# A change to a kernel

A Trainium2 kernel in raw Bass. Each change is traced through the code before it is run; then its result is given, and at the end why.

## The inputs

The reference program's inputs, by name, type and shape:

~~~text
x: float32 [8, 100, 512]
ctx_2048: float32 [8, 361, 512]
itok_BxS_0_1023: int32 [8, 100]
mask_BxS2_ik0: int32 [8, 361]
mask_BxS2_ff1: float32 [8, 361]
L0_xattn_W_kvc: float32 [512, 128]
L0_xattn_W_dq: float32 [512, 192]
L0_xattn_W_uq: float32 [192, 2048]
L0_xattn_W_qr: float32 [192, 1024]
L0_xattn_W_uk: float32 [128, 2048]
L0_xattn_W_kr: float32 [128, 64]
L0_xattn_W_uv: float32 [128, 2048]
L0_xattn_W_o: float32 [2048, 512]
L0_ffn_router_w: float32 [512, 8]
L0_ffn_gate_up_w: float32 [8, 512, 512]
L0_ffn_down_w: float32 [8, 256, 512]
L0_ffn_shared_gate_w: float32 [512, 256]
L0_ffn_shared_up_w: float32 [512, 256]
L0_ffn_shared_down_w: float32 [256, 512]
L1_xattn_Wq: float32 [512, 512]
L1_xattn_bq: float32 [512]
L1_xattn_Wk: float32 [512, 512]
L1_xattn_bk: float32 [512]
L1_xattn_Wv: float32 [512, 512]
L1_xattn_bv: float32 [512]
L1_xattn_Wo: float32 [512, 512]
L1_xattn_bo: float32 [512]
L1_xattn_ln_gamma: float32 [512]
L1_xattn_ln_beta: float32 [512]
L1_xattn_residual_scale: float32 []
L1_ffn_w1: float32 [2048, 512]
L1_ffn_w2: float32 [512, 2048]
L2_xattn_Wq: float32 [512, 512]
L2_xattn_bq: float32 [512]
L2_xattn_Wk: float32 [512, 512]
L2_xattn_bk: float32 [512]
L2_xattn_Wv: float32 [512, 512]
L2_xattn_bv: float32 [512]
L2_xattn_Wo: float32 [512, 512]
L2_xattn_bo: float32 [512]
L2_ffn_w_gate_up: float32 [4096, 512]
L2_ffn_w_down: float32 [512, 2048]
L3_xattn_Wq: float32 [512, 512]
L3_xattn_bq: float32 [512]
L3_xattn_Wk: float32 [512, 512]
L3_xattn_bk: float32 [512]
L3_xattn_Wv: float32 [512, 512]
L3_xattn_bv: float32 [512]
L3_xattn_Wqf: float32 [64, 32]
L3_xattn_Wkf: float32 [64, 32]
L3_xattn_Wo: float32 [512, 512]
L3_xattn_bo: float32 [512]
L3_ffn_topk_idx: int32 [2, 256, 4]
L3_ffn_topk_weight: float32 [2, 256, 4]
L3_ffn_gate_weight: float32 [16, 352, 512]
L3_ffn_up_weight: float32 [16, 352, 512]
L3_ffn_down_weight: float32 [16, 512, 352]
~~~

## The kernel

This version passes the check below. Parts that the changes do not touch are left out, as marked.

~~~python
from contextlib import ExitStack
import concourse.bass as bass
import numpy as np
from concourse import mybir
ALU = mybir.AluOpType
ACT = mybir.ActivationFunctionType
AX = mybir.AxisListType
F32 = mybir.dt.float32
F32R = mybir.dt.float32r
BF16 = mybir.dt.bfloat16
I32 = mybir.dt.int32
P = 128
D = 512
KD = D // P
B, S = 8, 100
T = B * S
HALF = T // 2
# ... lines 18 to 20 left out
class Core:
    SHARED, SET_SIZES = 39, (68, 45)
    def __init__(self, nc, ctx, stages):
        self.nc, self.ctx, self.sems = nc, ctx, {}
        self.holders = [nc.alloc_semaphore(name=f"held_{n}") for n in range(self.SHARED + sum(self.SET_SIZES))]
# ... lines 26 to 29 left out
    def sem(self, name):
        if name not in self.sems:
            owner = name.split("_")[0] if name.split("_")[0] in self.stages else "shared"
            n, size = self.used[owner], self.SHARED
            self.used[owner] += 1
            if owner != "shared":
                parity = self.stages[owner] % 2
                size, at = self.SET_SIZES[parity], self.first_of(parity) + n
            else:
                at = n
            assert n < size, f"too many semaphores for {owner}"
            number = self.holders[at].num
            self.nc.release_semaphore(self.holders[at])
            self.sems[name] = self.holders[at] = self.nc.alloc_semaphore(name=name, num=number)
        return self.sems[name]
# ... lines 45 to 61 left out
def wait(engine, semaphore, value):
    if isinstance(value, int) and value <= 0:
        return
    engine.wait_ge(semaphore, value)
def product(pe, outs, weight_hi, weight_lo, moving, first, last):
    n = len(outs)
    for i in range(n):
        pe.matmul(outs[i], weight_hi, moving[i][0], start=first, stop=False)
        pe.matmul(outs[i], weight_hi, moving[i][1], start=False, stop=False)
    for i in range(n):
        mm = pe.matmul(outs[i], weight_lo, moving[i][0], start=False, stop=last)
    return mm
# ... lines 74 to 77 left out
        self.before, self.groups_before = number * B, number * (B // self.GROUP)
# ... lines 79 to 100 left out
    def deviation(self, act, g):
        c, cut = self.c, slice(g * self.GROUP, (g + 1) * self.GROUP)
        act.wait_ge(c.sem("ln_moments"), self.before + (g + 1) * self.GROUP)
        act.activation(c.ln_std[0:S, cut], c.ln_moments[0:S, cut, 1], ACT.Sqrt, bias=c.eps[0:S, 0:1]).then_inc(
            c.sem("ln_std"), 1)
# ... lines 106 to 112 left out
    def normalise(self, act, b):
        c = self.c
        act.wait_ge(c.sem("ln_shift"), self.groups_before + b // self.GROUP + 1)
        if b >= self.ring and self.last_rows is None:
            act.wait_ge(c.sem("ln_back"), self.backs_before + b - self.ring + 1)
        c.apart(act)
        act.activation(self.row(b), self.bank(b)[0:S, :], ACT.Identity, bias=c.ln_shift[0:S, b:b + 1],
                       scale=c.ln_inverse[0:S, b:b + 1]).then_inc(c.sem("ln_rows"), 1)
    def back(self, pe, b):
        c = self.c
        pe.wait_ge(c.sem("ln_rows"), self.before + b + 1)
        for k in range(KD):
            mm = pe.transpose(self.bank(b)[:, k * S:(k + 1) * S], self.row(b)[:, k * P:(k + 1) * P], c.identity[0:S, 0:S])
        mm.then_inc(c.sem("ln_back"), 1)
    def high(self, act, b):
        c = self.c
        act.wait_ge(c.sem("ln_back"), self.backs_before + b + 1)
        act.activation(c.xn_hi[:, :, b * S:(b + 1) * S], self.bank(b)[:, 0:KD * S].rearrange("p (k s) -> p k s", k=KD),
                       ACT.Copy).then_inc(c.sem("ln_xn_hi"), 1)
    def low(self, dve, b):
        c = self.c
        dve.wait_ge(c.sem("ln_xn_hi"), self.splits_before + b + 1)
        dve.tensor_tensor(c.xn_lo[:, :, b * S:(b + 1) * S], self.bank(b)[:, 0:KD * S].rearrange("p (k s) -> p k s", k=KD),
                          c.xn_hi[:, :, b * S:(b + 1) * S], ALU.subtract).then_inc(c.sem("ln_xn_lo"), 1)
    def wait_low(self, pe, batches):
        pe.wait_ge(self.c.sem("ln_xn_lo"), self.splits_before + batches)
    def root_table(self, act):
        act.wait_ge(self.c.sem("constants"), 2)
        act.activation(self.c.ln_spare[:, 0:1], self.c.eps[:, 0:1], ACT.Sqrt)
def wait_for_input(c, pe, st, batches=B):
    st.norm.wait_low(pe, min(batches, st.norm.batches))
# ... lines 144 to 150 left out
def half_back(n, pe, h):
    for b in half(n, h):
        n.back(pe, b)
# ... lines 154 to 165 left out
def half_act(n, act, h, between=None):
    if not n.split:
        return half_rows(n, act, h)
    pairs = half(n, h)[::2]
    for b in pairs:
        n.deviation(act, b // 2)
        if b > pairs[0]:
            n.high(act, b - 2)
            n.high(act, b - 1)
            if between:
                between()
        n.normalise(act, b)
        n.normalise(act, b + 1)
    n.high(act, pairs[-1])
    n.high(act, pairs[-1] + 1)
# ... lines 181 to 207 left out
    def __init__(self, name, index, chunks, blocks, tokens, scale, slabs_at, experts=0):
# ... lines 209 to 211 left out
        self.slabs_at, self.experts = slabs_at, experts
# ... lines 213 to 471 left out
    first = 1 if st.scale != "none" else 0
# ... lines 473 to 538 left out
class RoutedFfn(Ffn):
    ROUTED, TOP = 8, 2
    INNER, SLAB = 256, 3072
    TILES, ROWS = 20, 3
    ROUND = 1.5 * 2.0 ** 23
    def s(self, name):
        return self.c.sem(f"{self.name}_{name}")
# ... lines 546 to 565 left out
        at = np.cumsum([0, *widths])
# ... lines 567 to 603 left out
        at = self.slabs_at + 6 * e
# ... lines 605 to 608 left out
        at = self.slabs_at + 6 * self.ROUTED
# ... lines 610 to 780 left out
        before = None
# ... lines 782 to 851 left out
        e, step = self.ROUTED, self.s("ranking")
# ... lines 853 to 878 left out
        g, k, e, step = B, self.TOP, self.ROUTED, self.s("ranking")
# ... lines 880 to 935 left out
        e, t, step, done = self.ROUTED, self.TILES, self.s("ranking"), self.s("tables")
# ... lines 937 to 955 left out
    def dve(self, c, dve):
# ... lines 957 to 987 left out
        def sums(h):
            dve.wait_ge(self.s(f"sum_landed{h}"), 32)
            for x in range(2):
                first, second = (self.sum[:, k, 4 * h + 2 * x:4 * h + 2 * x + 2, :] for k in range(2))
# ... lines 992 to 1003 left out
class ChosenFfn:
    NAMES, TILES, PLACES = 4, 31, 32
# ... lines 1006 to 1012 left out
        self.slabs_at, self.experts = slabs_at, experts
        self.groups, self.slabs_each = tokens // P, 3 * blocks
    def s(self, name):
        return self.c.sem(f"{self.name}_{name}")
# ... lines 1017 to 1032 left out
        at = np.cumsum([0, e, P, self.PLACES, g, 1, P])
# ... lines 1034 to 1057 left out
        sp.dma_start(self.constants[:, :], c.a["places"]).then_inc(c.sem("names_landed"), 16)
# ... lines 1059 to 1065 left out
        g, k, e, step = self.groups, self.NAMES, self.experts, c.sem("places")
# ... lines 1067 to 1087 left out
        g, e, step, bank = self.groups, self.experts, c.sem("places"), c.psum[:, 7, :]
# ... lines 1089 to 1101 left out
    def early_places(self, c, dve):
        g, k, e, step = self.groups, self.NAMES, self.experts, c.sem("places")
        flat, tiles = self.products, self.PLACES
# ... lines 1105 to 1152 left out
        dve.wait_ge(step, 29)
# ... lines 1154 to 1161 stand in the diff
        hits, ids = self.tile_values[:, :, 0, :], self.tile_values[:, :, 1, :]
        dve.tensor_tensor(hits, self.own_tile[:, :].unsqueeze(2).broadcast_to([P, n, tiles]),
                          self.tile_ids.unsqueeze(1).broadcast_to([P, n, tiles]), ALU.is_equal).then_inc(step, 1)
        dve.wait_ge(step, 31)
        dve.tensor_tensor(hits, hits, self.counts_once[:, :].unsqueeze(2).broadcast_to([P, n, tiles]), ALU.mult).then_inc(
# ... lines 1167 to 1170 left out
                              ALU.mult).then_inc(c.sem("table_parts"), 1)
# ... lines 1172 to 1177 stand in the diff
        dve.tensor_scalar(self.rows_f[:, :], bank[:, tiles:2 * tiles], 0.5, self.beyond, ALU.is_lt, ALU.mult).then_inc(step, 1)
        dve.wait_ge(step, 33)
        dve.scalar_tensor_tensor(self.rows_f[:, :], bank[:, tiles:2 * tiles], -1.0, self.rows_f[:, :], ALU.add,
# ... lines 1181 to 1184 left out
        dve.tensor_tensor(over, self.ends[:, :].unsqueeze(1).broadcast_to([P, tiles, e]),
                          self.tile_ids.unsqueeze(2).broadcast_to([P, tiles, e]), ALU.is_le).then_inc(step, 1)
# ... lines 1187 to 1193 left out
    def table_pe(self, c, pe):
        n, tiles = self.groups * self.NAMES, self.PLACES
        pe.wait_ge(c.sem("table_parts"), 2 + self.groups)
        for x in range(n):
            mm = pe.matmul(c.psum[:, 5, 0:2 * tiles], self.lane_hits[:, x, :],
                           self.tile_values[:, x, :, :].rearrange("p x t -> p (x t)"), start=x == 0, stop=x == n - 1)
        mm.then_inc(c.sem("table_units"), 1)
# ... lines 1201 to 1203 left out
    def load_gate_up(self, c, sp, t, at):
# ... lines 1205 to 1207 left out
        sp.dma_start(self.gate_up[:, q, 0:wide * 512].rearrange("p (a n) -> p a n", a=wide),
                     c.slabs[bass.DynSlice(at, wide), :, :].rearrange("a p n -> p a n")).then_inc(landed, 16)
        sp.dma_start(self.gate_up[:, q, wide * 512:wide * 512 + left],
                     c.slabs[bass.DynSlice(at + wide, 1), :, 0:left].rearrange("a p n -> p (a n)")).then_inc(landed, 16)
# ... lines 1212 to 1381 left out
class Attention:
# ... lines 1383 to 1390 left out
        self.places = ([self.K_AT + j for j in range(4)] + [self.V_AT + j for j in range(4)]
                       + [self.Q_AT + j for j in range(4)] + [self.Q_AT + j for j in range(4)])
# ... lines 1393 to 1396 left out
        self.w_hi, self.w_lo = (c.sb(own, n + x, [P, 12, 512], F32R) for x in ("_w_hi", "_w_lo"))
        self.out_raw = c.sb(own, n + "_out_raw", [P, 2, 512])
        self.ctx_hi, self.ctx_lo = (c.sb(own, n + x, [P, 2, KD, CP], F32R) for x in ("_ctx_hi", "_ctx_lo"))
# ... lines 1400 to 1403 left out
        self.ctx_raw = c.sb(own, n + "_ctx_raw", [P, KD, CP])
# ... lines 1405 to 1418 left out
    def s(self, name):
        return self.c.sem(f"{self.name}_{name}")
# ... lines 1421 to 1428 left out
    def slab(self, c, sp, i):
        sp.dma_start(self.raw(i), c.slabs[self.slabs_at + i, :, :]).then_inc(self.landed(i)[0], 16)
# ... lines 1431 to 1437 left out
    def sync(self, c, sp):
# ... lines 1439 to 1451 left out
        def body(b, q, more, two_more):
            if two_more:
                sp.wait_ge(self.s("ctx_split"), b + 2)
                sp.dma_start(self.ctx_raw[:, :, :], c.a["ctx"][bass.DynSlice(b + 2, 1), :, :, :].rearrange(
                    "a p k t -> p (a k) t") if not isinstance(b, int) else c.a["ctx"][b + 2, :, :, :]).then_inc(
                        self.s("ctx_landed"), 16)
            self.sync_batch(c, sp, b)
            if isinstance(b, int) and b == 0:
                for i in (14, 15):
                    sp.wait_ge(self.s("w_split"), i - 1)
                    self.slab(c, sp, i)
# ... lines 1463 to 1475 left out
    def pool(self, c, pool):
# ... lines 1477 to 1483 left out
        def body(b, q, more, two_more):
            if two_more:
                self.split_context(pool, b + 2, q)
            if isinstance(b, int) and b == 0:
                for i in range(13, 16):
                    self.split_weight(pool, i)
# ... lines 1490 to 2030 left out
        def low(m, i):
            dve.wait_ge(self.s("o_hi"), i + 1)
            dve.tensor_tensor(c.xn_lo[:, m, tokens_of(b)], self.o[:, m % 2, :], c.xn_hi[:, m, tokens_of(b)],
                              ALU.subtract).then_inc(self.s("o_lo"), 1)
# ... lines 2035 to 2075 left out
        step = self.s("mask_steps")
# ... lines 2077 to 2163 left out
class LinearAttention(Attention):
    EARLY_UNITS = ()
    EPS = 1e-8
    PAIRS = HEADS // 2
# ... lines 2168 to 2188 left out
        at = 1536 + (m % 2 * 2 + x) * 384
# ... lines 2190 to 2330 left out
        i, step, bank = b * 4 + m, self.s("norm_steps"), 4 + m % 2
# ... lines 2332 to 2346 left out
class BitFfn:
# ... lines 2348 to 2355 left out
    def s(self, name):
        return self.c.sem(f"{self.name}_{name}")
# ... lines 2358 to 2424 left out
    def pe(self, c, pe):
# ... lines 2426 to 2437 left out
        def first():
            turn_x_whole(0)
            pe.wait_ge(self.s("w_whole"), KD)
        def body(i, before, now, after):
# ... lines 2442 to 2487 left out
    def act(self, c, act):
# ... lines 2489 to 2494 left out
        def first():
# ... lines 2496 to 2499 left out
        def body(i, before, now, after):
# ... lines 2501 to 2532 left out
    def dve(self, c, dve):
# ... lines 2534 to 2558 left out
        def body(i, before, now, after):
# ... lines 2560 to 2584 left out
        def first():
# ... lines 2586 to 2608 left out
class LatentAttention:
# ... lines 2610 to 2612 left out
    PAIRS = HEADS // 2
    KVC, KR = 3, 4
    RAW = 3
    FIRST = 4
    LAST = FIRST + 3 * PAIRS
    def __init__(self, name, index, slabs_at):
        self.name, self.index, self.slabs_at = name, index, slabs_at
    def s(self, name):
        return self.c.sem(f"{self.name}_{name}")
    def buffers(self, c, own):
        n, self.c = self.name, c
        self.q_rot = c.sb(own, n + "_q_rot", [P, self.PAIRS, T])
        self.q_latent = c.sb(own, n + "_q_latent", [P, self.HEADS - 4, T])
        self.w_hi, self.w_lo = (c.sb(own, n + x, [P, 5, 512], F32R) for x in ("_w_hi", "_w_lo"))
        self.w_raw = c.sb(own, n + "_w_raw", [P, self.RAW, 512])
# ... lines 2628 to 2631 left out
        with ExitStack() as late:
            self.out_w_hi, self.out_w_lo = (c.sb(late, n + x, [P, 2, 2, D], F32R) for x in ("_out_w_hi", "_out_w_lo"))
            self.o_hi, self.o_lo = (c.sb(late, n + x, [P, 2, 2, T], F32R) for x in ("_o_hi", "_o_lo"))
        for st in c.early:
            st.scratch(self.q_latent[:, 8:12, :].rearrange("p m t -> p (m t)"))
        self.ql_hi, self.ql_lo = (c.sb(own, n + x, [P, self.HEADS, S], F32R) for x in ("_ql_hi", "_ql_lo"))
# ... lines 2638 to 2643 stand in the diff
        self.l_turned = c.sb(own, n + "_l_turned", [P, 2, 3, P])
# ... lines 2645 to 2659 left out
    def q_latent_of(self, c, head):
        if isinstance(head, int):
            return c.xn[:, head, :] if head < 4 else self.q_latent[:, head - 4, :]
        return self.q_latent[:, bass.DynSlice(head - 4, 1), :].rearrange("p a t -> p (a t)")
    def steps(self, engine, body):
        body(0, 0, True)
        body(1, 1, True)
        with engine.Fori(1, self.PAIRS // 2 - 1) as i:
            body(i * 2, 0, True)
            body(i * 2 + 1, 1, True)
        body(self.PAIRS - 2, 0, True)
        body(self.PAIRS - 1, 1, False)
    def slab_landed(self, engine, n, j=0):
        engine.wait_ge(self.s(f"w_landed{n % 3}"), (j + n // 3 + 1) * 16)
# ... lines 2674 to 2677 left out
    def sync(self, c, sp):
        def slab(n, j=0):
            if not isinstance(j, int) or n + 3 * j >= 3:
                sp.wait_ge(self.s("w_split"), j * 3 + n - 2)
# ... lines 2682 to 2693 stand in the diff
                    slab(first + x, j)
            return body
        self.steps(sp, step(self.FIRST))
        sp.wait_ge(self.s("ctx_split"), 1)
        sp.dma_start(self.ctx_raw[:, :, :], c.a["ctx"][1, :, :, :]).then_inc(self.s("ctx_landed"), 16)
        def batch(b, q, more, two_more):
            if two_more:
                sp.wait_ge(self.s("ctx_split"), b + 2)
                sp.dma_start(self.ctx_raw[:, :, :], c.a["ctx"][bass.DynSlice(b + 2, 1), :, :, :].rearrange(
                    "a p k t -> p (a k) t") if not isinstance(b, int) else c.a["ctx"][b + 2, :, :, :]).then_inc(
                        self.s("ctx_landed"), 16)
        batches(sp, batch)
        self.steps(sp, step(self.LAST))
# ... lines 2707 to 2730 stand in the diff
        pool.tensor_copy(self.ids_f[:, :], self.ids[:, :]).then_inc(self.s("ids_f"), 1)
# ... lines 2732 to 2736 left out
        def batch(b, q, more, two_more):
            for m in range(4):
# ... lines 2739 to 2741 left out
                    self.low_latent_queries(c, pool, b + 1, m)
# ... lines 2743 to 2749 stand in the diff
            self.s("ctx_split"), 1)
# ... lines 2751 to 2756 left out
    def make_mask(self, c, pool, b, q):
        out, early, step = self.outside[:, q, :], self.early_enough, self.s("mask_steps")
# ... lines 2759 to 2761 left out
        pool.tensor_scalar(early, self.distance[:, :], 0.0, None, ALU.is_le).then_inc(step, 1)
        pool.tensor_scalar(out, self.distance[:, :], -float(self.LOOKBACK), None, ALU.is_ge).then_inc(step, 1)
        pool.wait_ge(step, b * 3 + 2)
        pool.tensor_tensor(out, out, early, ALU.mult).then_inc(step, 1)
# ... lines 2766 to 2768 left out
    def pe(self, c, pe):
        for b in range(B):
# ... lines 2771 to 2796 stand in the diff
                    at = (x * 2 + k) * P
                    uq = slice(k * P, (k + 1) * P)
                    mm = product(pe, [c.psum[:, 4, at:at + P]], self.w_hi[:, x, uq], self.w_lo[:, x, uq],
                                 [(self.w_hi[:, x, uk], self.w_lo[:, x, uk])], True, True)
            mm.then_inc(self.s("fused_units"), 1)
            pe.wait_ge(self.s("w_split"), j * 3 + self.FIRST + 3)
            wait(pe, self.s("rot_read"), j * 2)
            for x in range(2):
                for k in range(2):
                    w = slice((x * 2 + k) * P, (x * 2 + k + 1) * P)
                    mm = product(pe, [c.psum[:, 2 * x + h, 0:HALF] for h in range(2)], self.w_hi[:, 2, w],
# ... lines 2808 to 2814 stand in the diff
                    wait(pe, self.s("ql_copied"), j * 2)
                for k in range(2):
                    w = slice(k * P, (k + 1) * P)
# ... lines 2818 to 2823 stand in the diff
        for m in range(4):
            self.pe_piece(c, pe, 0, 0, m)
# ... lines 2826 to 2838 stand in the diff
            pe.wait_ge(self.s("out_w_lo"), j + 1)
            pe.wait_ge(self.s("o_lo"), j + 1)
# ... lines 2841 to 2852 left out
        def last_unit(h, m):
            j, u = self.PAIRS - 1, h * KD + m
            pe.wait_ge(self.s("added"), j * 4 + max(u - 3, 0))
            for x in range(2):
                w = slice(m * P, (m + 1) * P)
                mm = product(pe, [c.psum[:, u % 4, 0:HALF]], self.out_w_hi[:, j % 2, x, w], self.out_w_lo[:, j % 2, x, w],
# ... lines 2859 to 2867 stand in the diff
            wait(pe, self.s("l_turned"), b * 2)
# ... lines 2869 to 2906 left out
    def pe_batch(self, c, pe, b, q, more):
        turned = self.turned(c)
        for m in range(4):
            i = b * 4 + m
            wait(pe, self.s("turned_01"), i)
            for pair in range(2):
                pe.wait_ge(self.s("normalised"), i * 4 + 2 * pair + 2)
                for t, (a, z) in enumerate(KEY_TILES):
                    if pair == 0 and t == 2:
                        wait(pe, self.s("o_copied"), i)
# ... lines 2917 to 2922 left out
            if m < 3:
# ... lines 2924 to 2929 stand in the diff
                pe.wait_ge(self.s("l_turned"), b * 2 + 2)
            for t, (a, z) in enumerate(KEY_TILES):
                mm = pe.matmul(c.psum[:, 6, 0:4 * S], self.l_turned[0:z - a, q, t, :], turned[0:z - a, t, :],
# ... lines 2933 to 2953 stand in the diff
                self.s("fused_hi"), 1)
            if more:
                for x in range(3):
                    if x == 2:
                        act.wait_ge(self.s("rot_units"), j * 2 + 2)
                    high(x, self.FIRST + 3 + x, j)
            for x in range(2):
                act.wait_ge(self.s("ql_units"), j * 2 + x + 1)
                act.activation(self.q_latent_of(c, j * 2 + x).rearrange("p (h t) -> p h t", h=2),
                               c.psum[:, 4 + 2 * x:6 + 2 * x, 0:HALF], ACT.Copy).then_inc(self.s("ql_copied"), 1)
# ... lines 2964 to 2970 left out
        act.wait_ge(self.s("ql_copied"), self.HEADS)
# ... lines 2972 to 2974 left out
        batches(act, lambda b, q, more, two_more: self.act_batch(c, act, b, q, more, two_more))
# ... lines 2976 to 2983 stand in the diff
            if not isinstance(j, int) or j:
                act.wait_ge(self.s("out_units"), j * 4)
            if more:
                split_output(j + 1, 1 - q)
# ... lines 2988 to 2997 stand in the diff
    def act_context(self, act, b):
        act.wait_ge(self.s("ctx_landed"), (b + 1) * 16)
        act.wait_ge(self.s("piece0"), b)
        act.activation(self.ctx_hi[:, :, :], self.ctx_raw[:, :, :], ACT.Copy).then_inc(self.s("ctx_hi"), 1)
# ... lines 3002 to 3015 left out
    def queries_of(self, c, b, m):
        t, heads, pairs = tokens_of(b), slice(4 * m, 4 * m + 4), slice(2 * m, 2 * m + 2)
        return [(c.xn[:, :, t] if m == 0 else self.q_latent[:, 4 * m - 4:4 * m, t],
                 self.ql_hi[:, heads, :], self.ql_lo[:, heads, :]),
                (self.q_rot[:, pairs, t], self.qr_hi[:, pairs, :], self.qr_lo[:, pairs, :])]
# ... lines 3021 to 3031 stand in the diff
            act.activation(self.probs[:, g, :], self.probs[:, g, :], ACT.Exp, bias=self.lowest[:, g:g + 1],
                           scale=-1.0, accum_out=self.total[:, g:g + 1]).then_inc(self.s("exps"), 1)
    def act_batch(self, c, act, b, q, more, two_more):
        turned = self.turned(c)
        for m in range(4):
# ... lines 3037 to 3040 left out
            if more:
                act.wait_ge(self.s("s_units"), i * 2 + 2)
                self.act_queries(c, act, b + 1, m)
# ... lines 3044 to 3049 stand in the diff
            c.apart(act)
            act.activation(into, c.psum[:, 6, 0:4 * S].rearrange("p (g s) -> p g s", g=4), ACT.Copy).then_inc(
                self.s("o_copied"), 1)
            if two_more and m == 1:
# ... lines 3054 to 3066 stand in the diff
                              self.qc_hi[:, m, :].rearrange("p (h t) -> p h t", h=2), ALU.subtract).then_inc(
# ... lines 3068 to 3070 left out
        def step(j, q, more):
            dve.wait_ge(self.s("fused_hi"), j + 1)
# ... lines 3073 to 3078 stand in the diff
                for h in range(2):
                    dst = self.rotated(c, x)[:, h * HALF:(h + 1) * HALF].rearrange("p (b s) -> p b s", s=S)
                    ins = dve.tensor_tensor(dst, c.psum[:, 2 * x + h, 0:HALF].rearrange("p (b s) -> p b s", s=S),
                                            table[:, :].unsqueeze(1).broadcast_to([P, HALF // S, S]), ALU.mult)
                    if h == 0:
                        ins.then_inc(self.s("rot_first_half"), 1)
                ins.then_inc(self.s("rot_read"), 1)
            dve.wait_ge(self.s("rot_read"), j * 2 + 2)
            dve.wait_ge(self.s("rot_first_half"), j * 2 + 2)
# ... lines 3088 to 3094 stand in the diff
        for m in range(4):
# ... lines 3096 to 3101 left out
        self.dve_mask(c, dve, 0, 0, 0)
# ... lines 3103 to 3118 stand in the diff
            if not more:
# ... lines 3120 to 3127 left out
        def last_added(h, m):
            j, u = self.PAIRS - 1, h * KD + m
            dve.wait_ge(self.s("out_units"), j * 4 + u + 1)
# ... lines 3131 to 3137 stand in the diff
    def dve_piece(self, c, dve, b, q, m):
        bank = c.psum[:, 7, 0:CP]
        if m == 0:
            dve.wait_ge(self.s("l_hi"), b + 1)
            dve.wait_ge(self.s("latent"), b + 1)
            dve.tensor_tensor(self.l_lo[:, q, :], bank, self.l_hi[:, q, :], ALU.subtract).then_inc(self.s("l_lo"), 1)
# ... lines 3144 to 3158 left out
    def low_rotary_keys(self, dve, b, q):
        dve.wait_ge(self.s("kr_hi"), b + 1)
        dve.tensor_tensor(self.kr_lo[:, q, :], self.k_rot[:, 0, :], self.kr_hi[:, q, :], ALU.subtract).then_inc(
            self.s("kr_lo"), 1)
    def low_latent_queries(self, c, engine, b, m):
        i = b * 4 + m
        whole, high, low = self.queries_of(c, b, m)[0]
        engine.wait_ge(self.s("q_hi"), i * 2 + 1)
        c.apart(engine)
        engine.tensor_tensor(low, whole, high, ALU.subtract).then_inc(self.s("q_split"), 1)
    def low_rotary_queries(self, c, dve, b, m):
        i = b * 4 + m
        whole, high, low = self.queries_of(c, b, m)[1]
# ... lines 3172 to 3194 left out
    def dve_batch(self, c, dve, b, q, more):
        turned = self.turned(c)
        for m in range(4):
# ... lines 3198 to 3209 left out
            if m < 3 or more:
# ... lines 3211 to 3216 stand in the diff
    c.norms = []
    for n, st in enumerate(stages):
        before = stages[n - 1] if n else None
# ... lines 3220 to 3237 left out
def program(nc, a, out, stages):
    with ExitStack() as ctx:
        c = Core(nc, ctx, stages)
        c.a = a
        c.slabs, c.out = a["slabs"], out
        c.psum = ctx.enter_context(nc.psum_tensor("psum", [P, 8, 512], F32))
# ... lines 3244 to 3256 left out
        early = [st for st in stages if isinstance(st, ChosenFfn)]
        c.early = early
        for st in early:
            st.early_buffers(c, ctx)
        with ExitStack() as shared:
            c.xn_hi = c.sb(shared, "xn_hi", [P, KD, T], F32R)
            c.xn_lo = c.sb(shared, "xn_lo", [P, KD, T], F32R)
# ... lines 3264 to 3267 left out
        for st in stages:
# ... lines 3269 to 3335 left out
def tiles(w, rows, cols):
    full = np.zeros((rows * P, cols * P), w.dtype)
    full[:w.shape[0], :w.shape[1]] = w
    return full.reshape(rows, P, cols, P).transpose(0, 2, 1, 3)
def slabs(blocks):
    blocks = np.stack(blocks)
    pad = -len(blocks) % 4
    if pad:
        blocks = np.concatenate([blocks, np.zeros((pad, P, P), blocks.dtype)])
    return blocks.reshape(-1, 4, P, P).transpose(0, 2, 1, 3).reshape(-1, P, 512)
# ... lines 3346 to 3353 left out
        out.append(slabs([d[k, m] for m in range(KD) for k in range(nb)]))
# ... lines 3355 to 3362 left out
def l0f_slabs(i):
    experts = [(w[:, :w.shape[1] // 2], w[:, w.shape[1] // 2:], d)
# ... lines 3365 to 3378 left out
def l0f_arrays(i):
# ... lines 3380 to 3384 left out
    places = [every(np.arange(e)), every(np.arange(P)), every(np.arange(t)), (token + 1).reshape(P, -1),
# ... lines 3386 to 3390 left out
def l3f_arrays(i):
# ... lines 3392 to 3396 left out
    places = np.concatenate([every(np.arange(e)), every(lane), every(np.arange(32)), token + 1, (n + 1 + lane)[:, None],
# ... lines 3398 to 3404 left out
def attention_arrays(i, layer, name, more=()):
# ... lines 3406 to 3429 left out
def bit_arrays(i):
    pieces = [w.T.reshape(-1, P, w.shape[0]).transpose(1, 0, 2).reshape(P, KD, -1).transpose(1, 0, 2)
              for w in (i["L1_ffn_w1"], i["L1_ffn_w2"])]
    return {"bit_w": np.ascontiguousarray(np.concatenate(pieces))}
def l0x_slabs(i):
    kvc, dq = i["L0_xattn_W_kvc"], i["L0_xattn_W_dq"]
# ... lines 3436 to 3445 stand in the diff
            up = tiles(head(uq, h).T, 1, 2)[0]
            out.append(slabs([up[0], up[1], head(uk, h).T]))
# ... lines 3448 to 3464 left out
    at, stages = 0, []
# ... lines 3466 to 3495 left out
~~~

## The check

Each version is built for the chip and then run in the instruction-level simulator with its race detector on. The run must end, and the outputs must be finite and agree with the reference within bounds. A version can fail by a data race, a semaphore race, a deadlock, NaN or inf, wrong values, a read of memory that it has not written, or a refusal by the build. The simulator fills memory that was never written with NaN and refuses most reads of bytes that still belong to an earlier tile. The race detector takes semaphore waits and drains, with what follows from them, as order. Queue order serves between TensorE's matmuls and transposes, except in the row-tile case below; on another engine it does not order a compute instruction's write after an earlier compute instruction's read, whatever the distance. It also counts as data races, when nothing orders them, two engines on one PSUM bank and 32-partition quadrant, reads included; two matmuls from different row tiles of one tiling mode into one bank and quadrant; and two Pool instructions in which different Q7 cores both read or both write the same 16 partitions, the cores being counted from each operand's start partition. A wait on an engine's compute instruction covers its earlier compute instructions. Most reads of SBUF or PSUM bytes last written under another tensor's name are refused, padding included.

## Change 1, to the kernel above

~~~diff
--- before.py
+++ after.py
@@ -1154,8 +1154,8 @@
         dve.scalar_tensor_tensor(self.counts_once[:, :], self.repeated[:, :, :].rearrange("p g k -> p (g k)"), 0.5,
                                  self.counts_once[:, :], ALU.is_lt, ALU.mult).then_inc(step, 1)
         dve.wait_ge(step, 30)
-    def early_tables(self, c, dve):
-        g, k, e, step, tiles = self.groups, self.NAMES, self.experts, c.sem("places"), self.PLACES
+    def early_hits(self, c, dve):
+        g, k, step, tiles = self.groups, self.NAMES, c.sem("places"), self.PLACES
         n = g * k
         dve.tensor_tensor(self.lane_hits, self.own_lane[:, :].unsqueeze(2).broadcast_to([P, n, P]),
                           self.lane_ids.unsqueeze(1).broadcast_to([P, n, P]), ALU.is_equal).then_inc(c.sem("table_parts"), 1)
@@ -1172,6 +1172,8 @@
         dve.wait_ge(c.sem("table_parts"), 1 + g)
         dve.tensor_tensor(hits, hits, self.own_weight[:, :].unsqueeze(2).broadcast_to([P, n, tiles]), ALU.mult).then_inc(
             c.sem("table_parts"), 1)
+    def early_tables(self, c, dve):
+        e, step, tiles = self.experts, c.sem("places"), self.PLACES
         dve.wait_ge(c.sem("table_units"), 1)
         bank = c.psum[:, 5, 0:2 * tiles]
         dve.tensor_copy(self.slot_weights[:, :], bank[:, 0:tiles]).then_inc(c.sem("tables"), 1)
@@ -2638,6 +2640,8 @@
         self.qr_hi, self.qr_lo = (c.sb(own, n + x, [P, self.PAIRS, S], F32R) for x in ("_qr_hi", "_qr_lo"))
         self.ctx_raw = c.sb(own, n + "_ctx_raw", [P, KD, CP])
         self.ctx_hi, self.ctx_lo = (c.sb(own, n + x, [P, KD, CP], F32R) for x in ("_ctx_hi", "_ctx_lo"))
+        self.dq_hi, self.dq_lo = (x[:, :, :].rearrange("p k t -> p (k t)")[:, 0:2 * 512].rearrange("p (m n) -> p m n", m=2)
+                                  for x in (self.ctx_hi, self.ctx_lo))
         self.latent = c.sb(own, n + "_latent", [P, CP])
         self.l_hi, self.l_lo, self.kr_hi, self.kr_lo = (
             c.sb(own, n + x, [P, 2, CP], F32R) for x in ("_l_hi", "_l_lo", "_kr_hi", "_kr_lo"))
@@ -2682,12 +2686,13 @@
             src = (c.slabs[self.slabs_at + n + 3 * j, :, :] if isinstance(j, int) else
                    c.slabs[bass.DynSlice(j * 3 + (self.slabs_at + n), 1), :, :].rearrange("a p n -> p (a n)"))
             sp.dma_start(self.w_raw[:, n % 3, :], src).then_inc(self.s(f"w_landed{n % 3}"), 16)
+        for n in range(3):
+            slab(n)
         sp.dma_start(self.ctx_raw[:, :, :], c.a["ctx"][0, :, :, :]).then_inc(self.s("ctx_landed"), 16)
-        for n in range(self.FIRST):
-            slab(n)
         for name, buffer in (("cos_q", self.cos_q), ("sin_q", self.sin_q), ("cos_k", self.cos_k), ("sin_k", self.sin_k),
                              ("ids", self.ids), ("positions", self.positions)):
             sp.dma_start(buffer[:, :], c.a[name]).then_inc(self.s(name + "_landed"), 16)
+        slab(3)
         def step(first):
             def body(j, q, more):
                 for x in range(3):
@@ -2707,24 +2712,34 @@
     def pool(self, c, pool):
         pool.wait_ge(c.sem("residual_ready"), self.index + 1)
         def low(place, n, j=0):
-            pool.wait_ge(self.s("w_hi"), j * 3 + n + 1)
+            pool.wait_ge(self.s("w_hi"), j * 3 + n - 1)
             pool.tensor_tensor(self.w_lo[:, place, :], self.w_raw[:, n % 3, :], self.w_hi[:, place, :],
                                ALU.subtract).then_inc(self.s("w_split"), 1)
-        pool.wait_ge(self.s("ctx_landed"), 16)
-        pool.tensor_copy(self.ctx_hi[:, :, :], self.ctx_raw[:, :, :]).then_inc(self.s("ctx_hi"), 1)
-        self.context_low(pool, 0)
-        for n, place in ((0, self.KVC), (1, self.KR)):
+        for n in range(2):
+            pool.wait_ge(self.s("w_hi"), n + 1)
+            pool.tensor_tensor(self.dq_lo[:, n, :], self.w_raw[:, n, :], self.dq_hi[:, n, :], ALU.subtract).then_inc(
+                self.s("w_split"), 1)
+        for n, place in ((2, self.KVC), (3, self.KR)):
             self.slab_landed(pool, n)
-            pool.tensor_copy(self.w_hi[:, place, :], self.w_raw[:, n % 3, :]).then_inc(self.s("w_hi"), 1)
-            low(place, n)
-        low(0, 2)
-        low(1, 3)
-        def step(first):
-            def body(j, q, more):
-                for x in range(3):
-                    low(x, first + x, j)
-            return body
-        self.steps(pool, step(self.FIRST))
+            pool.tensor_copy(self.w_hi[:, place, :], self.w_raw[:, n % 3, :]).then_inc(self.s("kv_hi"), 1)
+            pool.wait_ge(self.s("kv_hi"), n - 1)
+            pool.tensor_tensor(self.w_lo[:, place, :], self.w_raw[:, n % 3, :], self.w_hi[:, place, :],
+                               ALU.subtract).then_inc(self.s("w_split"), 1)
+        def step(j, q, more):
+            for x in range(3):
+                low(x, self.FIRST + x, j)
+            if isinstance(j, int) and j == 0:
+                pool.wait_ge(self.s("ctx_landed"), 16)
+                pool.wait_ge(self.s("qc_units"), 2)
+                pool.tensor_copy(self.ctx_hi[:, :, :], self.ctx_raw[:, :, :]).then_inc(self.s("ctx_hi"), 1)
+                self.context_low(pool, 0)
+        def last_step(j, q, more):
+            for x in range(3):
+                n, cols = self.LAST + x, slice(0, 512 if x else 2 * P)
+                pool.wait_ge(self.s("w_hi"), j * 3 + n - 1)
+                pool.tensor_tensor(self.last_place(self.w_lo, q, x), self.w_raw[:, n % 3, cols],
+                                   self.last_place(self.w_hi, q, x), ALU.subtract).then_inc(self.s("w_split"), 1)
+        self.steps(pool, step)
         pool.wait_ge(self.s("ql_units"), self.HEADS)
         pool.wait_ge(self.s("ids_landed"), 16)
         pool.wait_ge(self.s("positions_landed"), 16)
@@ -2743,7 +2758,9 @@
                 if m == 1 and two_more:
                     self.context_low(pool, b + 2)
         batches(pool, batch)
-        self.steps(pool, step(self.LAST))
+        self.steps(pool, last_step)
+    def last_place(self, w, q, x):
+        return w[:, x + 2 * q, :] if x else w[:, 0, 2 * P * q:2 * P * (q + 1)]
     def context_low(self, pool, b):
         pool.wait_ge(self.s("ctx_hi"), b + 1)
         pool.tensor_tensor(self.ctx_lo[:, :, :], self.ctx_raw[:, :, :], self.ctx_hi[:, :, :], ALU.subtract).then_inc(
@@ -2771,26 +2788,28 @@
             if b == 7:
                 pe.wait_ge(c.sem("ranks"), 3)
             self.norm.turn(pe, b)
-        for b in range(B):
-            self.norm.back(pe, b)
-        wait_for_input(c, pe, self)
-        pe.wait_ge(self.s("w_split"), self.FIRST)
-        for m in range(2):
+        def query_latent(m, h):
+            pe.wait_ge(self.s("w_split"), m + 1)
+            self.norm.wait_low(pe, 4 * h + 4)
             for k in range(KD):
                 w = slice(k * P, (k + 1) * P)
-                mm = product(pe, [c.psum[:, 2 * m + h, 0:HALF] for h in range(2)], self.w_hi[:, m, w], self.w_lo[:, m, w],
-                             [tuple(x[:, k, h * HALF:(h + 1) * HALF] for x in (c.xn_hi, c.xn_lo)) for h in range(2)],
-                             k == 0, k == KD - 1)
-            mm.then_inc(self.s("qc_units"), 1)
+                mm = product(pe, [c.psum[:, 2 * m + h, 0:HALF]], self.dq_hi[:, m, w], self.dq_lo[:, m, w],
+                             [tuple(x[:, k, h * HALF:(h + 1) * HALF] for x in (c.xn_hi, c.xn_lo))], k == 0, k == KD - 1)
+            if h:
+                mm.then_inc(self.s("qc_units"), 1)
+        half_back(self.norm, pe, 0)
+        for m in range(2):
+            query_latent(m, 0)
+            self.norm.back(pe, 4 + 2 * m)
+            self.norm.back(pe, 5 + 2 * m)
+        for m in range(2):
+            query_latent(m, 1)
         pe.wait_ge(self.s("qc_lo"), 2)
         qc = [[tuple(x[:, k, h * HALF:(h + 1) * HALF] for x in (self.qc_hi, self.qc_lo)) for h in range(2)]
               for k in range(2)]
         def step(j, q, more):
             pe.wait_ge(self.s("w_split"), j * 3 + self.FIRST + 2)
             wait(pe, self.s("ql_copied"), j * 2 - 1)
-            if isinstance(j, int) and j == 1:
-                for st in c.early:
-                    st.table_pe(c, pe)
             for x in range(2):
                 uk = slice(2 * P, 3 * P)
                 for k in range(2):
@@ -2808,7 +2827,7 @@
                                  self.w_lo[:, 2, w], qc[k], k == 0, k == 1)
                 mm.then_inc(self.s("rot_units"), 1)
             pe.wait_ge(self.s("fused_lo"), j + 1)
-            if isinstance(j, int) and j == 1:
+            if not isinstance(j, int) or j > 1:
                 pe.wait_ge(c.sem("tables"), 2)
             for x in range(2):
                 if x:
@@ -2818,6 +2837,10 @@
                     mm = product(pe, [c.psum[:, 4 + 2 * x + h, 0:HALF] for h in range(2)], self.fused_hi[:, x, w],
                                  self.fused_lo[:, x, w], qc[k], k == 0, k == 1)
                 mm.then_inc(self.s("ql_units"), 1)
+            if isinstance(j, int) and j == 1:
+                pe.wait_ge(self.s("ql_copied"), 3)
+                for st in c.early:
+                    st.table_pe(c, pe)
         self.steps(pe, step)
         pe.wait_ge(self.s("ql_copied"), self.HEADS)
         pe.wait_ge(self.s("rot_read"), self.HEADS)
@@ -2826,13 +2849,9 @@
         self.pe_scores(c, pe, 0, 0, 0)
         batches(pe, lambda b, q, more, two_more: self.pe_batch(c, pe, b, q, more))
         def fuse_output(j, q):
-            pe.wait_ge(self.s("w_split"), j * 3 + self.LAST + 3)
-            wait(pe, self.s("out_w_lo"), j)
-            for x in range(2):
-                uv = slice(x * P, (x + 1) * P)
-                mm = product(pe, [c.psum[:, 4 + x, :]], self.w_hi[:, 0, uv], self.w_lo[:, 0, uv],
-                             [(self.w_hi[:, 1 + x, :], self.w_lo[:, 1 + x, :])], True, True)
-            mm.then_inc(self.s("out_w_units"), 1)
+            if not isinstance(j, int) or j > 1:
+                pe.wait_ge(self.s("out_w_lo"), j)
+            self.pe_fuse_output(c, pe, j, q)
         def out(j, q, more):
             if more:
                 fuse_output(j + 1, 1 - q)
@@ -2859,9 +2878,18 @@
                              [tuple(o[:, j % 2, x, h * HALF:(h + 1) * HALF] for o in (self.o_hi, self.o_lo))],
                              x == 0, x == 1)
             mm.then_inc(self.s("out_units"), 1)
-        fuse_output(0, 0)
         pe.wait_ge(self.s("o_copied"), B * 4)
         self.steps(pe, out)
+    def fused_bank(self, j):
+        return 2 if isinstance(j, int) and j == 0 else 4
+    def pe_fuse_output(self, c, pe, j, q):
+        pe.wait_ge(self.s("w_split"), j * 3 + self.LAST + 3)
+        uv_hi, uv_lo = (self.last_place(w, q, 0) for w in (self.w_hi, self.w_lo))
+        for x in range(2):
+            uv = slice(x * P, (x + 1) * P)
+            mm = product(pe, [c.psum[:, self.fused_bank(j) + x, :]], uv_hi[:, uv], uv_lo[:, uv],
+                         [(self.last_place(self.w_hi, q, 1 + x), self.last_place(self.w_lo, q, 1 + x))], True, True)
+        mm.then_inc(self.s("out_w_units"), 1)
     def pe_piece(self, c, pe, b, q, m):
         bank = c.psum[:, 7, 0:CP]
         if m == 0:
@@ -2924,6 +2952,8 @@
                 self.pe_scores(c, pe, b, q, m + 1)
             elif more:
                 self.pe_scores(c, pe, b + 1, 1 - q, 0)
+            else:
+                self.pe_fuse_output(c, pe, 0, 0)
             pe.wait_ge(self.s("turned_01"), i + 1)
             pe.wait_ge(self.s("turned_2"), i + 1)
             if m == 0:
@@ -2933,21 +2963,41 @@
                                start=t == 0, stop=t == 2)
             mm.then_inc(self.s("pv_units"), 1)
     def act(self, c, act):
-        self.norm.root_table(act)
-        for h in range(2):
-            half_act(self.norm, act, h)
         def high(place, n, j=0):
             self.slab_landed(act, n, j)
             act.activation(self.w_hi[:, place, :], self.w_raw[:, n % 3, :], ACT.Copy).then_inc(self.s("w_hi"), 1)
-        act.wait_ge(self.s("w_hi"), 2)
-        high(0, 2)
-        high(1, 3)
+        norm = self.norm
+        norm.root_table(act)
+        norm.deviation(act, 0)
+        for m in range(2):
+            self.slab_landed(act, m)
+            act.activation(self.dq_hi[:, m, :], self.w_raw[:, m, :], ACT.Copy).then_inc(self.s("w_hi"), 1)
+        norm.normalise(act, 0)
+        norm.normalise(act, 1)
+        norm.deviation(act, 1)
+        norm.high(act, 0)
+        norm.high(act, 1)
+        norm.normalise(act, 2)
+        norm.normalise(act, 3)
+        norm.high(act, 2)
+        norm.high(act, 3)
+        norm.deviation(act, 2)
+        high(0, self.FIRST)
+        norm.normalise(act, 4)
+        norm.normalise(act, 5)
+        norm.deviation(act, 3)
+        norm.high(act, 4)
+        norm.high(act, 5)
+        norm.normalise(act, 6)
+        norm.normalise(act, 7)
+        norm.high(act, 6)
+        norm.high(act, 7)
+        for x in range(1, 3):
+            high(x, self.FIRST + x)
         for m in range(2):
             act.wait_ge(self.s("qc_units"), m + 1)
             act.activation(self.qc_hi[:, m, :].rearrange("p (h t) -> p h t", h=2), c.psum[:, 2 * m:2 * m + 2, 0:HALF],
                            ACT.Copy).then_inc(self.s("qc_hi"), 1)
-        for x in range(3):
-            high(x, self.FIRST + x)
         def step(j, q, more):
             act.wait_ge(self.s("fused_units"), j + 1)
             act.activation(self.fused_hi[:, :, :].rearrange("p x n -> p (x n)"), c.psum[:, 4, :], ACT.Copy).then_inc(
@@ -2976,8 +3026,7 @@
         act.wait_ge(self.s("pv_units"), B * 4)
         act.wait_ge(self.s("o_copied"), B * 4)
         def split_output(j, q):
-            act.wait_ge(self.s("out_w_units"), j + 1)
-            act.activation(self.out_w_hi[:, q, :, :], c.psum[:, 4:6, :], ACT.Copy).then_inc(self.s("out_w_hi"), 1)
+            self.high_fused(c, act, j, q)
             for x in range(2):
                 act.activation(self.o_hi[:, q, x, :], self.q_latent_of(c, j * 2 + x), ACT.Copy).then_inc(self.s("o_hi"), 1)
         def out(j, q, more):
@@ -2988,10 +3037,7 @@
                 if isinstance(j, int) and j + 2 >= self.PAIRS:
                     return
                 for x in range(3):
-                    high(x, self.LAST + 6 + x, j)
-        split_output(0, 0)
-        for x in range(3):
-            high(x, self.LAST + 3 + x)
+                    self.high_last(act, j, 2, q, x)
         self.steps(act, out)
         c.norms[self.index + 1].root_table(act)
         half_act(c.norms[self.index + 1], act, 0)
@@ -3021,11 +3067,21 @@
     def act_queries(self, c, act, b, m):
         for whole, high, _ in self.queries_of(c, b, m):
             act.activation(high, whole, ACT.Copy).then_inc(self.s("q_hi"), 1)
-    def high_output(self, act, b, m):
-        if isinstance(b, int) and b == B - 1 and m < 3:
-            n = self.LAST + m
-            self.slab_landed(act, n)
-            act.activation(self.w_hi[:, m, :], self.w_raw[:, n % 3, :], ACT.Copy).then_inc(self.s("w_hi"), 1)
+    def high_output(self, c, act, b, m):
+        if isinstance(b, int) and b == B - 1:
+            if 0 < m < 3:
+                act.wait_ge(self.s("o_copied"), b * 4 + 1)
+                act.activation(self.o_hi[:, 0, m - 1, :], self.q_latent_of(c, m - 1), ACT.Copy).then_inc(self.s("o_hi"), 1)
+            for n in ((0, 1, 2), (3,), (4, 5), ())[m]:
+                self.high_last(act, 0, n // 3, n // 3, n % 3)
+    def high_last(self, act, j, ahead, q, x):
+        n, cols = self.LAST + 3 * ahead + x, slice(0, 512 if x else 2 * P)
+        self.slab_landed(act, n, j)
+        act.activation(self.last_place(self.w_hi, q, x), self.w_raw[:, n % 3, cols], ACT.Copy).then_inc(self.s("w_hi"), 1)
+    def high_fused(self, c, act, j, q):
+        at = self.fused_bank(j)
+        act.wait_ge(self.s("out_w_units"), j + 1)
+        act.activation(self.out_w_hi[:, q, :, :], c.psum[:, at:at + 2, :], ACT.Copy).then_inc(self.s("out_w_hi"), 1)
     def act_exps(self, c, act, i):
         for g in range(4):
             act.wait_ge(self.s("masked"), i * 4 + g + 1)
@@ -3044,6 +3100,8 @@
                 self.act_piece(c, act, b + 1, 1 - q, m)
             if m < 3 or more:
                 self.act_exps(c, act, i + 1)
+            else:
+                self.high_fused(c, act, 0, 0)
             act.wait_ge(self.s("pv_units"), i + 1)
             into = (c.xn if m == 0 else self.q_latent)[:, (0 if m == 0 else m * 4 - 4):(4 if m == 0 else m * 4), tokens_of(b)]
             act.wait_ge(self.s("q_split"), i + 1)
@@ -3054,13 +3112,11 @@
                 self.act_context(act, b + 2)
             if two_more and m == 2:
                 self.act_distance(c, act, b + 2)
-            self.high_output(act, b, m)
+            self.high_output(c, act, b, m)
     def dve(self, c, dve):
         for h in range(2):
             half_dve(self.norm, dve, h)
             half_low(self.norm, dve, h)
-        for st in c.early:
-            st.early_places(c, dve)
         for m in range(2):
             dve.wait_ge(self.s("qc_hi"), m + 1)
             dve.tensor_tensor(self.qc_lo[:, m, :].rearrange("p (h t) -> p h t", h=2), c.psum[:, 2 * m:2 * m + 2, 0:HALF],
@@ -3073,6 +3129,11 @@
             dve.tensor_tensor(self.fused_lo[:, :, :].rearrange("p x n -> p (x n)"), c.psum[:, 4, :],
                               self.fused_hi[:, :, :].rearrange("p x n -> p (x n)"), ALU.subtract).then_inc(
                                   self.s("fused_lo"), 1)
+            for st in c.early:
+                if isinstance(j, int) and j == 0:
+                    st.early_places(c, dve)
+                if isinstance(j, int) and j == 1:
+                    st.early_hits(c, dve)
             for x, table in enumerate((self.cos_q, self.sin_q)):
                 dve.wait_ge(self.s("rot_units"), j * 2 + x + 1)
                 wait(dve, self.s("q_rotated"), j)
@@ -3088,7 +3149,7 @@
             out = self.q_rot[:, j, :] if isinstance(j, int) else self.q_rot[:, bass.DynSlice(j, 1), :].rearrange(
                 "p a t -> p (a t)")
             dve.tensor_tensor(out, self.rotated(c, 0), self.rotated(c, 1), ALU.add).then_inc(self.s("q_rotated"), 1)
-            if isinstance(j, int) and j == 0:
+            if isinstance(j, int) and j == 1:
                 for st in c.early:
                     st.early_tables(c, dve)
         self.steps(dve, step)
@@ -3103,16 +3164,9 @@
         self.dve_normalise(c, dve, 0)
         batches(dve, lambda b, q, more, two_more: self.dve_batch(c, dve, b, q, more))
         def split_output(j, q):
-            dve.wait_ge(self.s("out_w_hi"), j + 1)
-            dve.tensor_tensor(self.out_w_lo[:, q, :, :], c.psum[:, 4:6, :], self.out_w_hi[:, q, :, :],
-                              ALU.subtract).then_inc(self.s("out_w_lo"), 1)
+            self.low_fused(c, dve, j, q)
             for x in range(2):
-                dve.wait_ge(self.s("o_hi"), j * 2 + x + 1)
-                ins = dve.tensor_tensor(self.o_lo[:, q, x, :], self.q_latent_of(c, j * 2 + x), self.o_hi[:, q, x, :],
-                                        ALU.subtract)
-                if x == 0:
-                    ins.then_inc(self.s("o_lo_first"), 1)
-            ins.then_inc(self.s("o_lo"), 1)
+                self.low_output(c, dve, j, q, x)
         def out(j, q, more):
             if more:
                 split_output(j + 1, 1 - q)
@@ -3131,7 +3185,6 @@
             dve.wait_ge(self.s("added"), j * 4)
             into = c.residual[:, m, h * HALF:(h + 1) * HALF]
             dve.tensor_tensor(into, into, c.psum[:, u % 4, 0:HALF], ALU.add).then_inc(self.s("added"), 1)
-        split_output(0, 0)
         self.steps(dve, out)
         dve.wait_ge(self.s("added"), self.PAIRS * 4 + KD)
         dve.nop().then_inc(c.sem("residual_ready"), 1)
@@ -3211,6 +3264,19 @@
                 self.dve_normalise(c, dve, i + 1)
             if more and m == 2:
                 self.low_rotary_keys(dve, b + 1, 1 - q)
+            if not more and m >= 2:
+                self.low_output(c, dve, 0, 0, m - 2)
+            if not more and m == 3:
+                self.low_fused(c, dve, 0, 0)
+    def low_fused(self, c, dve, j, q):
+        at = self.fused_bank(j)
+        dve.wait_ge(self.s("out_w_hi"), j + 1)
+        dve.tensor_tensor(self.out_w_lo[:, q, :, :], c.psum[:, at:at + 2, :], self.out_w_hi[:, q, :, :],
+                          ALU.subtract).then_inc(self.s("out_w_lo"), 1)
+    def low_output(self, c, dve, j, q, x):
+        dve.wait_ge(self.s("o_hi"), j * 2 + x + 1)
+        dve.tensor_tensor(self.o_lo[:, q, x, :], self.q_latent_of(c, j * 2 + x), self.o_hi[:, q, x, :],
+                          ALU.subtract).then_inc(self.s("o_lo" if x else "o_lo_first"), 1)
 def make_norms(c, stages):
     number = backs = splits = 0
     ring = c.ln_squares[:, :, :].rearrange("p k t -> p (k t)")[:, 0:6 * D].rearrange("p (r d) -> p r d", r=6)
@@ -3436,10 +3502,10 @@
     uq, qr, uk, kr, uv, o = (i[f"L0_xattn_W_{x}"] for x in ("uq", "qr", "uk", "kr", "uv", "o"))
     heads, rot = LatentAttention.HEADS, LatentAttention.ROT
     exchanged = np.concatenate([np.arange(rot // 2, rot), np.arange(rot // 2)])
-    out = [slabs([t for t in tiles(kvc, KD, 1)[:, 0]]),
-           slabs([np.concatenate([w, w], 1) for w in (kr, kr[:, exchanged])])]
     q_latent = tiles(dq, KD, 2)
-    out += [slabs([q_latent[k, m] for k in range(KD)]) for m in range(2)]
+    out = [slabs([q_latent[k, m] for k in range(KD)]) for m in range(2)]
+    out += [slabs([t for t in tiles(kvc, KD, 1)[:, 0]]),
+            slabs([np.concatenate([w, w], 1) for w in (kr, kr[:, exchanged])])]
     head = lambda w, h: w[:, h * P:(h + 1) * P]
     for j in range(heads // 2):
         for h in (2 * j, 2 * j + 1):
~~~

### Trace

1. Hunks in order.
- `early_tables` is split into `early_hits` and `early_tables`; semaphores `places`, `table_parts`, `tables`, PSUM bank 5.
- `dq_hi`/`dq_lo` become views of `ctx_hi`/`ctx_lo`.
- Sync: slabs 0 to 2 come first, then ctx, then the tables, then slab 3.
- Pool: dq low parts, a new `kv_hi`, the context split moved into step 0, and `last_step` with `last_place`.
- PE: `query_latent` by halves on banks 0 to 3; `table_pe` at the end of j=1; `tables` wait for j>1; `pe_fuse_output(0, 0)` inside batch 7, banks 2 and 3.
- Act: an explicit order of norm work; `high_output` now also writes `o_hi[:, 0, ...]` in batch 7; `high_last`; `high_fused`.
- DVE: early work moved into steps 0 and 1; `low_output` and `low_fused` in batch 7.
- Host: slab order dq, dq, kvc, kr.

2. Do the weight counts still agree? Act increments `w_hi` twice for dq, then three times per step. Pool `low` waits for `j * 3 + n - 1`: with n=4, j=0 that is 3, the first `high(0, self.FIRST)`. In the last phase n=LAST gives 3+3·PAIRS, against 2+3·PAIRS already made. `w_split` reaches 4 after dq, dq, kvc, kr, which matches FIRST. Slab 3 waits for 1 and slab 4 for 2, so act's early `high(0, 4)` is fed by sync and Pool without needing later act work. The counts agree.

3. Is the dq view safe under `ctx_hi`? Pool's `tensor_copy(self.ctx_hi...)` follows `pool.wait_ge(self.s("qc_units"), 2)`. PE reached that after `w_split` 2, so the Pool reads, act writes and PE reads of dq are all behind it. The tensor's name is the same. Closed by that wait.

4. Is `query_latent` free to write banks 0 and 2 in the first half? `self.norm.wait_low(pe, 4 * h + 4)` waits for the low parts of batches 0 to 3. The body of `bank(b)` is left out; if bank b serves batch b, these waits free banks 0 to 3, and `back(4)` to `back(7)` use 4 to 7. No fault is shown.

5. Table work: PE at j=1 finishes ql into banks 4 to 7, then waits `ql_copied` 3, which is act's copy of banks 4 and 5 for j=1. Then `table_pe` writes bank 5. DVE's `early_hits` follows fused_lo 2, before the rotary reads, so `table_parts` can be reached. `early_tables` ends DVE step 1. At j=2 the fused product writes bank 4, and the write to bank 5 waits for `tables` 2. There is no cycle. The scratch in `q_latent[:, 8:12]` is overwritten by act from j=6 on, behind `fused_lo` 7 from DVE. Closed.

6. `kv_hi` adds one semaphore to this stage. About 53 other names are visible, above 45, so the set is the one of 68; the full number cannot be formed from the printed lines.

7. Last phase, weights: act at b=7, m=0 takes slabs LAST to LAST+2, m=1 takes LAST+3, m=2 takes LAST+4 and LAST+5 into places 3 and 4. KVC and KR were last read for the pieces of b=7, issued in b=6; act at b=7 has waited for later `pv_units`. Slab LAST+3 needs `w_split` LAST+1 from Pool's `last_step`, after Pool's batches; Pool's printed work in a batch is for b+1 or b+2. No cycle is shown.

8. Fused output for j=0: PE writes banks 2 and 3 where `pe_scores` of the next unit would stand. Act and DVE read them, and out(0) waits `out_w_lo` 1 and `o_lo` 1. For j=1 banks 4 and 5 are used after `turned_01`, `turned_2` and all `o_copied`. Closed as far as printed.

9. Where do `o_hi` and `out_w_hi` live? They are allocated in `with ExitStack() as late:`, which closes before `self.ql_hi, self.ql_lo` and the rest are allocated from `own`. The later buffers therefore take over the freed bytes. Bytes per partition from the start of the late block, with T=800, S=100, HEADS=16, PAIRS=8:
- out_w_hi: 2·2·512·4 = 8192, at 0 to 8192; out_w_lo 8192 to 16384; o_hi 2·2·800·4 = 12800, at 16384 to 29184; o_lo 29184 to 41984.
- ql_hi 16·100·4 = 6400, at 0 to 6400; ql_lo 6400 to 12800; qr_hi 8·100·4 = 3200, at 12800 to 16000; qr_lo 16000 to 19200; then ctx_raw.

HEADS is 16 because four m of four heads make a batch and `q_latent` has at least 12 rows past the first 4. The placement assumes the freed space is reused from its start; `c.sb` itself is left out.

10. Previously all `o_hi` writes came after `act.wait_ge(self.s("pv_units"), B * 4)`. Now `high_output` at b=7, m=1 executes `act.activation(self.o_hi[:, 0, m - 1, :], ...)`, bytes 16384 to 19584. That covers qr_lo pairs 1 to 7, pairs 6 and 7 at 18400 to 19200. Are those still read? `queries_of` gives pairs `2 * m` to `2 * m + 2` with `self.qr_lo` as a moving operand, so the scores of m=3 read pairs 6 and 7.

11. When do those scores run? In `pe_batch`, `self.pe_scores(c, pe, b, q, m + 1)` is issued in iteration m, so scores of m=3 belong to PE iteration m=2 of b=7, i=30. Act's write at m=1, i=29, stands behind `act.wait_ge(self.s("pv_units"), i + 1)`, value 30, and `o_copied` 29. `pv_units` 30 is the last matmul of PE iteration m=1, issued after scores of m=2 but before scores of m=3. No printed wait puts act behind the scores of m=3, and PE's wait for `normalised` of i=30 depends on act's exps of i=30, which precede the `o_hi` write in act's program. So nothing orders the two accesses either way.

12. The Trainium skill (the architecture overview) says engines run in parallel and synchronise only through semaphores, so act's write and PE's read are free to meet.

13. The other early writes: o_hi[0,1] at 19584 to 22784 falls on ctx_raw, whose last use was in b=6. `high_fused(0)` over ql_hi follows `out_w_units` 1, which PE issues after the last scores. `low_fused` over ql_lo follows act. Where `o_lo` falls depends on CP, whose value is left out.

14. Forecast: the fault met first is act's write of `o_hi[:, 0, 0, :]` over the bytes of `qr_lo` while PE still has the scores of b=7, m=3 to read. It is unordered on every schedule, so a data race is reported; a refusal of the foreign bytes, or wrong values, would be the next forms. The remaining doubts are the unseen allocator and the semaphore total.

Verdict before the run: it fails with a data race (chance of passing: 22 in 100).

### Result

The version failed with a data race.

~~~text
RaceCondition: Single-core race (core 0)
READ(l0x_qr_lo) without proper synchronization with prior op WRITE(l0x_o_hi) which is Activation instruction #372, but this READ is only synchronized with Activation instructions through #371.
Prior Instruction I-17360 : ACT Activation wait:S[l0x_o_copied]>=29 out=[dt.float32r@l0x_o_hi_set:[[3200, 128], [1, 800]]] in=[dt.float32@xn_set:[[3200, 128], [1, 800]], 0, 1, 0] func=ActivationFunctionType.Copy  update:S[l0x_o_hi]++1
Current Instruction I-5208 :  PE Matmult out=[dt.float32@psum_set:[[4096, 100], [1, 362]]] in=[dt.float32r@l0x_kr_hi_set+362:[[724, 64], [1, 362]], dt.float32r@l0x_qr_lo_set+600:[[800, 64], [1, 100]]] start_tensor_calc=False stop_tensor_calc=True tile_size=(64, 128) tile_position=(0, 0) 
~~~

## Trying a fix

Steps 10 and 11 found it: I-17360 is the `o_hi` write behind `o_copied` 29, and I-5208 reads `l0x_qr_lo_set+600`, pair 6, in the m=3 scores. A repair can put the write behind those scores; act's `pv_units` 31 wait at m=2 does so.

~~~diff
--- before.py
+++ after.py
@@ -3070,7 +3070,8 @@
     def high_output(self, c, act, b, m):
         if isinstance(b, int) and b == B - 1:
-            if 0 < m < 3:
+            if m == 2:
                 act.wait_ge(self.s("o_copied"), b * 4 + 1)
-                act.activation(self.o_hi[:, 0, m - 1, :], self.q_latent_of(c, m - 1), ACT.Copy).then_inc(self.s("o_hi"), 1)
+                for x in range(2):
+                    act.activation(self.o_hi[:, 0, x, :], self.q_latent_of(c, x), ACT.Copy).then_inc(self.s("o_hi"), 1)
             for n in ((0, 1, 2), (3,), (4, 5), ())[m]:
                 self.high_last(act, 0, n // 3, n // 3, n % 3)
~~~

At m=2 act has waited for `pv_units` 31, which PE raises after the m=3 scores, so the last reads of `qr_lo` precede both writes. The `o_hi` counts stay. DVE's `low_output` at m=2 now waits longer; its turning of unit 30 likely stands earlier in that iteration, so no cycle is expected. The main risk is a second race among the early writes over reused bytes or in the reordered table work, which the first one hid. Chance of passing: 77 in 100.

The patched version passed the check.

The pass confirms the cause: the first `o_hi` write, moved from m=1 to m=2, now stands behind `pv_units` 31; the second was already at m=2. The patch cures the fault and gives up only the first write's earlier place. That DVE turns unit 30 before `low_output` was a guess at left-out lines; the pass shows no deadlock. The patched version was not run on a chip.

## Why change 1 failed

Before the change every `o_hi` write followed `act.wait_ge(self.s("pv_units"), B * 4)`, so it came after all the scores. Where a later buffer has taken over bytes from a closed scope, a write to them under the old name that follows its uses must be ordered after its last use, read or write. The rule comes from the code and the Trainium skill's architecture overview: engines synchronise only through semaphores. A chip could read `o_hi` values as queries, so it is harmed too; not run there.

The trace in hindsight. Steps 9 to 11 decided it: the reused bytes, then the missing order between act's m=1 write and the m=3 scores.

Step 13 is false in "whose last use was in b=6": sync, `act_context` and `context_low` handle `b + 2` under `two_more`, so `ctx_raw` is last used in b=5. The conclusion about `o_hi[0,1]` stands.

Step 10 is false in "as a moving operand": the message's output has 100 partitions and 362 columns, so `qr_lo` is the stationary operand and `kr_hi` the moving one. The read, and so the race, is the same.

Step 9 rested on reuse from the start of the freed space; the message confirms that `o_hi` and `qr_lo` share bytes. CP, which step 13 lacked, is 362, from `l0x_kr_hi_set+362`. Steps 4 and 6 rested on left-out lines; the patched version's pass supports them in the simulator.

To carry over. When a write to a buffer from a closed allocation scope, one that follows the uses of later buffers on its bytes, is moved earlier, find which later buffers share its bytes and check that a wait or a drain, or what follows from one, puts their last use, read or write, before the new write, including uses issued one iteration ahead.
